# A change to a kernel

A Trainium2 kernel in Tile for eight cores. Each change is traced through the code before it is run; then its result is given, and at the end why.

## The inputs

From the reference program:

~~~python
kernel_name = 'mk_adj_preln_d1_adj_r2_1e0d8c'
_drawn_inputs = setup_float32
def setup_float32(seed: int=0):
    np.random.seed(seed)
    _w = jnp.asarray
    def _rec_inputs():
        import jax
        import jax.numpy as jnp
        _gk = jax.random.key(0)
        x = -0.0005207 + 1.001 * jax.random.normal(jax.random.fold_in(_gk, 1), (3327, 256), jnp.float32)
        _a = jax.random.bernoulli(jax.random.fold_in(_gk, 2), 0.00961827, (3327, 3327))
        _a = jnp.logical_or(_a, jnp.eye(3327, dtype=bool))
        _af = _a.astype(jnp.float32)
        _af = _af * jax.random.uniform(jax.random.fold_in(_gk, 3), (3327, 3327), jnp.float32, 0.05, 1)
        adj = _af
        return (x, adj)
    x, adj = _rec_inputs()
    def _L0_gnn_setup():
        import jax, jax.numpy as jnp
        import numpy as np
        N, D_IN, D_ATTN, STEPS, P_NUC, TAU = (2048, 256, 64, 2, 0.9, 1.0)
        LN_EPS = 1e-05
        def _xavier(key, shape):
            fan_in, fan_out = (shape[-2], shape[-1])
            lim = np.sqrt(6.0 / (fan_in + fan_out))
            return jax.random.uniform(key, shape, jnp.float32, -lim, lim)
        def _adj_from_feats(Xa, W1, W2, W3):
            Q = Xa @ W1
            K = Xa @ W3
            logits = Q @ W2 @ K.T / TAU
            idx = jnp.argsort(-logits, axis=1)
            vals = jnp.take_along_axis(logits, idx, axis=1)
            csum = jnp.cumsum(jax.nn.softmax(vals, axis=1), axis=1)
            k_i = jnp.sum(csum < P_NUC, axis=1) + 1
            ranks = jnp.arange(logits.shape[1])[None, :]
            keep_sorted = ranks < k_i[:, None]
            inv = jnp.argsort(idx, axis=1)
            keep = jnp.take_along_axis(keep_sorted, inv, axis=1)
            masked = jnp.where(keep, logits, -jnp.inf)
            return jax.nn.softmax(masked, axis=1)
        key = jax.random.key(0)
        ks = jax.random.split(key, 9)
        return {'X': jax.random.normal(ks[0], (N, D_IN), jnp.float32), 'S': jax.random.uniform(ks[1], (N, N), jnp.float32), 'W1': _xavier(ks[2], (D_IN, D_ATTN)), 'W2': _xavier(ks[3], (D_ATTN, D_ATTN)), 'W3': _xavier(ks[4], (D_IN, D_ATTN)), 'U1': _xavier(ks[5], (STEPS, D_IN, D_IN)), 'U2': _xavier(ks[6], (STEPS, D_IN, D_IN)), 'U3': _xavier(ks[7], (STEPS, D_IN, D_IN)), 'gamma': jnp.ones((D_IN,), jnp.float32), 'beta': jnp.zeros((D_IN,), jnp.float32)}
    _L0_gnn_all = _L0_gnn_setup()
    _L0_gnn_in = {k: v for k, v in _L0_gnn_all.items() if k in ('W1', 'W2', 'W3', 'U1', 'U2', 'U3', 'gamma', 'beta')}
    del _L0_gnn_all
    return {'x': x, 'adj': adj, 'L0_gnn_W1': _L0_gnn_in['W1'], 'L0_gnn_W2': _L0_gnn_in['W2'], 'L0_gnn_W3': _L0_gnn_in['W3'], 'L0_gnn_U1': _L0_gnn_in['U1'], 'L0_gnn_U2': _L0_gnn_in['U2'], 'L0_gnn_U3': _L0_gnn_in['U3'], 'L0_gnn_gamma': _L0_gnn_in['gamma'], 'L0_gnn_beta': _L0_gnn_in['beta']}
def setup_float32(seed=0):
    import zlib
    import numpy as np
    out = dict(_drawn_inputs(seed))
    spreads = {'L0_gnn_gamma': (1.0, 0.2), 'L0_gnn_beta': (0.0, 0.1)}
    factors = {}
    for name, (base, spread) in spreads.items():
        noise = np.random.default_rng([zlib.crc32(name.encode()), seed]).standard_normal(out[name].shape)
        drawn = base * np.exp(spread * noise) if base else spread * noise
        out[name] = jnp.asarray(drawn.astype(out[name].dtype))
    for name, factor in factors.items():
        out[name] = (out[name] * factor).astype(out[name].dtype)
    return out
def setup_inputs():
    return {k: jnp.asarray(v).astype(jnp.bfloat16) for k, v in setup_float32(0).items()}
~~~

## The kernel

This version passes the check below. Parts that the changes do not touch are left out, as marked.

~~~python
import numpy as np
import concourse.bass as bass
from concourse import mybir
from concourse.masks import make_identity
A = mybir.AluOpType
F = mybir.ActivationFunctionType
AX = mybir.AxisListType
BF = mybir.dt.bfloat16
F16 = mybir.dt.float16
F32 = mybir.dt.float32
U32 = mybir.dt.uint32
N = 3327
NP = 3328
OWN = 416
QW = 832
D = 256
DA = 64
EPS = 1e-5
KA = 256
PN = 0.9
ROUNDS = 8
FA = 960
NB = 26
PIECES = ((2, 0, 13), (2, 13, 13), (3, 0, 26))
CH = ((2048, 5632), (2560, 7168))
WSCALE = 16384.0
LOGSCALE = 14 * float(np.log(2.0))
GROUPS = [list(range(8))]
QT = [(0, 128), (128, 128), (256, 128), (384, 32)]
def input_shard_spec():
    return {}
def kernel(tc, ins, outs):
# ... lines 33 to 38 left out
    V, S, G, PE = nc.vector, nc.scalar, nc.gpsimd, nc.tensor
    flag_np = np.ones((8, 32), np.float32)
    flag_np[7, 31] = 0.0
    flags = nc.inline_tensor(flag_np, name="rowflags")
    gm_np = (np.arange(128)[:, None] % 32 == np.arange(128)[None, :] % 32).astype(np.float32)
    gmat = nc.inline_tensor(gm_np, name="gmat")
    pid = nc.sync.partition_id()
    row0 = pid * OWN
    last = nc.s_assert_le(pid * OWN + (OWN - 1) - (pid // 7), N - 1)
    with tc.sbuf_pool(name="c", bufs=1) as cp, \
         tc.sbuf_pool(name="big", bufs=1) as bp, \
         tc.sbuf_pool(name="wt", bufs=2) as wp, \
         tc.sbuf_pool(name="w", bufs=3) as sp, \
         tc.psum_pool(name="psl", bufs=2) as pl, \
         tc.psum_pool(name="pss", bufs=2) as ps, \
         tc.psum_pool(name="psa", bufs=2) as pa:
        one1 = cp.tile([1, 1], F32, name="one1")
        V.memset(one1[:], 1.0)
        warm = cp.tile([1, 1], F32, name="warm")
        S.activation(warm[:], one1[:], F.Exp)
        xo = cp.tile([128, 4, D], BF, name="xo")
# ... lines 60 to 62 left out
        w1 = cp.tile([128, 2, DA], BF, name="w1")
        w3 = cp.tile([128, 2, 2, DA], BF, name="w3")
        w2 = cp.tile([DA, 2, DA], BF, name="w2")
# ... lines 66 to 70 left out
        So = bp.tile([128, 4, NP], BF, name="So", tag="big1")
# ... lines 72 to 76 left out
        flag = cp.tile([32, 1], F32, name="flag")
        nc.sync.dma_start(out=flag[:], in_=flags[bass.ds(pid, 1), :].rearrange("a p -> p a"))
        gm = cp.tile([128, 128], F32, name="gm")
        nc.sync.dma_start(out=gm[:], in_=gmat[:, :])
        u12 = cp.tile([128, 2, 2, 2, D], BF, name="u12")
        for i, U in enumerate((U1, U2)):
            for s in range(2):
                nc.sync.dma_start(out=u12[:, s, :, i, :], in_=U[s, :, :].rearrange("(k p) f -> p k f", p=128))
        u3 = cp.tile([128, 2, 2, D], BF, name="u3")
        nc.sync.dma_start(out=u3[:], in_=U3[:, :, :].rearrange("s (k p) f -> p s k f", p=128))
        gb = cp.tile([128, 2, D], BF, name="gb")
        nc.sync.dma_start(out=gb[:, 0, :], in_=gam[:].partition_broadcast(128))
        nc.sync.dma_start(out=gb[:, 1, :], in_=bet[:].partition_broadcast(128))
        idb = cp.tile([128, 128], BF, name="idb")
        idf = cp.tile([128, 128], F32, name="idf")
        make_identity(nc, idf[:])
        V.tensor_copy(idb[:], idf[:])
        idh = cp.tile([128, 128], F16, name="idh")
        G.tensor_copy(idh[:], idf[:])
        gmh = cp.tile([128, 128], F16, name="gmh")
        G.tensor_copy(gmh[:], gm[:])
        onesb = cp.tile([128, 1], BF, name="onesb")
        V.memset(onesb[:], 1.0)
        mhalf = cp.tile([128, 4], F32, name="mhalf")
        V.memset(mhalf[:], -0.5)
        snd = cp.tile([128, 4, D], BF, name="snd")
        def ln_stats(src, n):
            st = sp.tile([128, 6], F32, name="lnst")
            mv = sp.tile([128, 2], F32, name="lnmv")
            rs = sp.tile([128, 2], F32, name="lnrs")
            V.bn_stats(st[:n], src)
            V.bn_aggr(mv[:n], st[:n])
            V.tensor_scalar(rs[:n, 0:1], mv[:n, 1:2], EPS, None, A.add)
            G.tensor_tensor(rs[:n, 0:1], rs[:n, 0:1], mhalf[:n, 0:1], A.pow)
            return mv, rs
        mv4 = cp.tile([128, 4, 2], F32, name="mv4")
        V.memset(mv4[:], 1.0)
        rs4 = cp.tile([128, 2, 4], F32, name="rs4")
        for t, (o, n) in enumerate(QT):
            st = sp.tile([128, 6], F32, name="lnst")
            V.bn_stats(st[:n], xo[:n, t, :])
            V.bn_aggr(mv4[:n, t, :], st[:n])
        V.tensor_scalar(rs4[:, 0, :], mv4[:, :, 1], EPS, None, A.add)
        G.tensor_tensor(rs4[:, 0, :], rs4[:, 0, :], mhalf[:], A.pow)
        V.scalar_tensor_tensor(rs4[:, 1, :], mv4[:, :, 0], -1.0, rs4[:, 0, :], A.mult, A.mult)
        for t, (o, n) in enumerate(QT):
            if t % 2 == 0:
                S.activation(snd[:n, t, :], xo[:n, t, :], F.Relu, bias=rs4[:n, 1, t:t + 1], scale=rs4[:n, 0, t:t + 1])
            else:
                V.tensor_scalar(snd[:n, t, :], xo[:n, t, :], rs4[:n, 0, t:t + 1], rs4[:n, 1, t:t + 1], A.mult, A.add)
                V.tensor_scalar(snd[:n, t, :], snd[:n, t, :], 0.0, None, A.max)
        def transpose_feat(src, dst, pool=ps, tag="s"):
            for k in range(2):
                p = pool.tile([128, OWN], BF, name="ptr", tag=tag)
                for t, (o, n) in enumerate(QT):
                    PE.transpose(p[:, o:o + n], src(t, n)[:, 128 * k:128 * (k + 1)], idb[:n, :n])
                V.tensor_copy(dst[:, k, :], p[:])
        hT = cp.tile([128, 2, OWN], BF, name="hT")
        transpose_feat(lambda t, n: snd[:n, t, :], hT)
        def proj_k(src, dst, o, n, pool=ps, tag="s"):
            pk = pool.tile([128, n], F32, name="pk", tag=tag)
            for k in range(2):
                PE.matmul(pk[:], w3[:, k, :, :].rearrange("p a f -> p (a f)"), src[:, k, o:o + n], start=(k == 0), stop=(k == 1))
            V.tensor_copy(dst[:, o:o + n], pk[:])
        def proj_q(src, dst, o, n):
            pq = ps.tile([DA, n], F32, name="pq", tag="s")
            for k in range(2):
                PE.matmul(pq[:], w1[:, k, :], src[:, k, o:o + n], start=(k == 0), stop=(k == 1))
            qT = sp.tile([DA, n], BF, name="qT%d" % n)
            S.activation(qT[:], pq[:], F.Copy)
            pq2 = ps.tile([128, n], F32, name="pq2", tag="s")
            PE.matmul(pq2[:], w2[:].rearrange("p a f -> p (a f)"), qT[:], start=True, stop=True)
            S.activation(dst[:, o:o + n], pq2[:], F.Copy)
        def gather_rows(src, w, sfx, shared, sems, cc):
            main, tail = shared
            inc = cc.remote_dma_broadcast_einops(main[:], src[:, 0:3, :], remote_sem=sems[0], repeat="R p t f -> S p R t f")
            cc.remote_dma_broadcast_einops(tail[:], src[0:32, 3, :], remote_sem=sems[1], repeat="R p f -> S p R f")
        def merge_tail(tail, dst):
            for g in range(4):
                eng = nc.sync
                eng.dma_start(out=dst[32 * g:32 * g + 32, :, :], in_=tail[:].rearrange("p (h g) f -> p g h f", g=4)[:, g, :, :])
        def blocks(main, tail):
            for b in range(NB):
                yield b, (main[:, b // 3, b % 3, :] if b < 24 else tail[:, b - 24, :])
        kT = cp.tile([128, OWN], BF, name="kT")
        proj_k(hT, kT, 0, OWN)
        KT0 = cp.tile([128, 8, OWN], BF, name="KT0", tag="KT")
        HG = bp.tile([128, 8, 3, D], BF, name="HG", tag="HG")
        HGs = bp.tile([32, 8, D], BF, name="HGs", tag="HGs")
        HGt = bp.tile([128, 2, D], BF, name="HGt", tag="HGt")
        with tc.collective(replica_groups=GROUPS, shared_outs=[KT0[:], HG[:], HGs[:]], sems=3) as cc:
            s = cc.sems
            cc.remote_dma_broadcast_einops(KT0[:], kT[:], remote_sem=s[0], repeat="R p f -> S p R f")
            gather_rows(snd, D, "h", (HG, HGs), s[1:], cc)
            cc.wait_inc(s[0], 16, acquire=[KT0[:]])
            cc.wait_inc(s[1], 16, acquire=[HG[:]])
            cc.wait_inc(s[2], 16, acquire=[HGs[:]])
        merge_tail(HGs, HGt)
        q2T0 = cp.tile([128, OWN], BF, name="q2T0")
        proj_q(hT, q2T0, 0, OWN)
        E = bp.tile([128, 3, NP], F16, name="E")
        ED = bp.tile([128, QW], F16, name="ED")
# ... lines 179 to 181 left out
        WAIT = "wait"
        class Side:
            def __init__(self, gen, ch):
                self.gen, self.stop, self.ch = gen, False, ch
            def run(self, budget):
                while budget > 0 and not self.stop:
                    c = next(self.gen, None)
                    if c is None:
                        return
                    if c == WAIT:
                        self.stop = len(pend) > 0 or self.fresh
                    else:
                        budget -= c
            def flush(self, limit):
                self.fresh = len(pend) > 0
                for _ in range(min(limit, len(pend))):
                    pend.pop(0)()
            def next_round(self):
                self.fresh = False
                self.stop = len(pend) > 0 and self.stop
            def finish(self):
                self.next_round()
                while True:
                    self.flush(99)
                    self.fresh = self.stop = False
                    c = next(self.gen, None)
                    if c is None:
                        break
                self.flush(99)
        def attention(q2T, KTg, sfx, side, early=None):
            KTf = KTg[:].rearrange("p r f -> p (r f)")
            def t_(shape, name, dt=F32):
                return cp.tile(shape, dt, name=name + sfx, tag=name)
# ... lines 215 to 223 left out
            ja = wp.tile([128, NP], F16, name="ja" + sfx, tag="ja", bufs=1)
            jp = wp.tile([128, 2, QW], F16, name="jp" + sfx, tag="jp", bufs=1)
            jm = wp.tile([128, NP], F16, name="jm" + sfx, tag="W")
            jv = wp.tile([128, NP], F16, name="jv" + sfx, tag="jv", bufs=1)
# ... lines 228 to 230 left out
            def logit(p, o, n, a, b, h, g=0):
                PE.matmul(p, q2T[64 * h:64 * h + 64, o:o + n], KTf[64 * h:64 * h + 64, a:b],
                          start=True, stop=True, tile_position=(64 * h, 32 * g))
            def logits_d():
                p = pl.tile([128, 1024], F32, name="plog", tag="L")
                for g in range(4):
                    for h, (a, b) in enumerate(((0, 512), (512, QW))):
                        logit(p[32 * g:32 * g + 32, a:b], 384, 32, g * QW + a, g * QW + b, h, g)
                return p
            PM = [(c, min(c + 512, N)) for c in range(0, N, 512)]
            PX = [(0, FA), (FA, FA + 1024), (FA + 1024, FA + 2048), (FA + 2048, N)]
            def first_pivot(t):
                V.tensor_scalar(t0[t][:, 0:1], T[:, t:t + 1], 1.0 / N, None, A.mult)
                V.tensor_scalar(t0[t][:, 1:2], T[:, t:t + 1], -1.0 / N, None, A.mult)
            def logits_phase():
                steps = []
                def at(time, fn, *args):
                    steps.append((time, len(steps), fn, args))
                m7s = [sp.tile([128, 8], F32, name="m7") for t in range(3)]
                nm7 = [len(PM)] * 3
                if early:
                    m7s[0:2], nm7[0:2] = early, [5, 5]
                t4s = [cp.tile([128, 5], F32, name="t4%d" % t + sfx, tag="t4%d" % t) for t in range(3)]
                md = sp.tile([128, 1], F32, name="md")
                md2 = sp.tile([128, 2], F32, name="md2")
                mr = sp.tile([1, 4, 32], F32, name="mr")
                td = sp.tile([128, 2], F32, name="td")
                held, seq = {}, []
                def max_tile():
                    seq.append(0)
                    pool, tag = ((ps, "s"), (pa, "a"))[(len(seq) - 1) // 2 % 2]
                    return pool.tile([128, 512], F32, name="pmx", tag=tag)
                def max_mm(t, i):
                    for j in range(i, min(i + 2, len(PM))):
                        a, b = PM[j]
                        pm = held[t, j] = max_tile()
                        logit(pm[:, 0:b - a], QT[t][0], 128, a, b, j % 2)
                    if j == i:
                        seq.append(0)
                def max_piece(t, i):
                    a, b = PM[i]
                    V.tensor_reduce(m7s[t][:, i:i + 1], held[t, i][:, 0:b - a], AX.X, A.max)
                def late_mm(t, i):
                    for j in range(i, min(i + 2, 3)):
                        r0, r1 = 3 * j, min(3 * j + 3, 8)
                        pm = held[t, j] = max_tile()
                        h, (o, n) = j % 2, QT[t]
                        PE.matmul(pm[:, 0:160 * (r1 - r0)], q2T[64 * h:64 * h + 64, o:o + n], KTg[64 * h:64 * h + 64, r0:r1, KA:OWN],
                                  start=True, stop=True, tile_position=(64 * h, 0))
                    if j == i:
                        seq.append(0)
                def late_piece(t, i):
                    V.tensor_reduce(m7s[t][:, 2 + i:3 + i], held[t, i][:, 0:(480, 480, 319)[i]], AX.X, A.max)
                def max_end(t):
                    V.tensor_reduce(nmx[:, t:t + 1], m7s[t][:, 0:nm7[t]], AX.X, A.max)
                    V.tensor_scalar(nmx[:, t:t + 1], nmx[:, t:t + 1], -1.0, LOGSCALE, A.mult, A.add)
                def max_mm_d():
                    for i in range(2):
                        held["d", i] = max_tile()
                    for g in range(4):
                        for i, (a, b) in enumerate(((0, 512), (512, QW))):
                            logit(held["d", i][32 * g:32 * g + 32, 0:b - a], 384, 32, g * QW + a, g * QW + b, i, g)
                def max_d(i):
                    V.tensor_reduce(md2[:, i:i + 1], held["d", i][:, 0:(512, QW - 512)[i]], AX.X, A.max)
                def max_d2():
                    V.tensor_tensor(md[:], md2[:, 0:1], md2[:, 1:2], A.max)
                def max_d3():
                    held["mt"] = ps.tile([1, 128], F32, name="pmt", tag="s")
                    PE.matmul(held["mt"][:], md[:], idf[:], start=True, stop=True)
                def max_d4():
                    V.tensor_reduce(mr[:, 0, :], held["mt"][:].rearrange("o (g r) -> o r g", g=4), AX.X, A.max)
                    V.tensor_copy(mr[:, 1:4, :], mr[:, 0:1, :].to_broadcast([1, 3, 32]))
                def max_d5():
                    held["m2"] = ps.tile([128, 1], F32, name="pmt2", tag="s")
                    PE.matmul(held["m2"][:], mr[:].rearrange("o g r -> o (g r)"), one1[:], start=True, stop=True)
                def max_d6():
                    V.tensor_scalar(nmx[:, 3:4], held["m2"][:], -1.0, LOGSCALE, A.mult, A.add)
                def exp_mm(t, i):
                    a, b = PX[i]
                    p = held["x", t, i] = pl.tile([128, 1024], F32, name="plog", tag="L")
                    for h, c in enumerate(range(a, b, 512)):
                        q = min(c + 512, b)
                        logit(p[:, c - a:q - a], QT[t][0], 128, c, q, h)
                def exp_piece(t, i):
                    a, b = PX[i]
                    S.activation(E[:, t, a:b], held["x", t, i][:, 0:b - a], F.Exp, bias=nmx[:, t:t + 1], accum_out=t4s[t][:, i:i + 1])
                def exp_end(t):
                    V.tensor_reduce(T[:, t:t + 1], t4s[t][:, 0:len(PX)], AX.X, A.add)
                    if t == 2:
                        V.tensor_reduce(yc[:, 2:3], t4s[t][:, 1:len(PX)], AX.X, A.add)
                    first_pivot(t)
                def exp_mm_d():
                    held["xd"] = logits_d()
                def exp_d():
                    p = held["xd"]
                    S.activation(ED[:, 0:QW - 1], p[:, 0:QW - 1], F.Exp, bias=nmx[:, 3:4], accum_out=td[:, 0:1])
                    S.activation(ED[0:96, QW - 1:QW], p[0:96, QW - 1:QW], F.Exp, bias=nmx[0:96, 3:4], accum_out=td[0:96, 1:2])
                def exp_d2():
                    pt = ps.tile([128, 2], F32, name="ptd", tag="s")
                    PE.matmul(pt[:], gm[:], td[:], start=True, stop=True)
                    V.tensor_reduce(T[:, 3:4], pt[:], AX.X, A.add)
                    first_pivot(3)
                    marks_d(t0[3][:, 0:1])
                V.memset(td[:], 0.0)
                ML, XL = 1.15, 1.0
                for t, m, x in ((0, 0.0, 2.4), (1, 3.3, 7.8), (2, 5.6, 11.6)) if early else ((0, 0.0, 4.5), (1, 5.5, 10.2), (2, 10.3, 14.6)):
                    for i, (a, b) in enumerate(PX):
                        at(x + 1.1e-3 * a - XL, exp_mm, t, i)
                        at(x + 1.1e-3 * a, exp_piece, t, i)
                    if early and t < 2:
                        for i in range(3):
                            if i % 2 == 0:
# ... lines 343 to 346 left out
                    for i in range(len(PM)):
                        late = 0.4 if t == 1 and i > 2 else 0.0
                        if i % 2 == 0:
                            at(m + 0.6 * i + late - ML, max_mm, t, i)
                        at(m + 0.6 * i + late, max_piece, t, i)
                    at(m + 4.0 + late, max_end, t)
                dd = -2.2 if early else 0.0
                at(dd + 4.4 - ML, max_mm_d)
                for i in range(2):
# ... lines 356 to 363 left out
                at(dd + 10.3, exp_d2)
                if early:
                    at(9.9, exp_end, 0)
                    at(9.95, dve_0, 0)
# ... lines 368 to 371 left out
                    at(15.5, exp_end, 2)
                else:
                    at(14.4, exp_end, 0)
                    at(14.45, dve_0, 0)
# ... lines 376 to 383 left out
            jb = wp.tile([128, NP], F16, name="jb" + sfx, tag="W")
            def relu_b():
                V.tensor_scalar(jb[:], E[:, 1, :], t0[1][:, 0:1], 0.0, A.subtract, A.max)
            def fold_0():
                pf0["c"] = ps.tile([128, 2, 64], F32, name="pfc", tag="s")
                pf0["d"] = ps.tile([128, 2, 64], F32, name="pfd", tag="s")
                for k in range(2):
                    fold(pf0["d"][:, k, :], gmh, jp[:, k, :], QW)
                fold(pf0["c"][:, 1, :], idh, jb[:], NP)
            def dve_0(t):
                V.tensor_scalar(jv[:], E[:, t, :], t0[t][:, 0:1], 0.0, A.is_ge, A.add, accum_out=curs[0][:, 1, t:t + 1])
            def first_bracket():
                V.tensor_scalar(ths[0][:, 0, 0, :], T[:], 1.0 / N, None, A.mult)
                V.tensor_scalar(ths[0][:, 1, 0, :], T[:], -1.0 / N, None, A.mult)
                V.tensor_scalar(cst[:], T[:], PN, None, A.mult)
                V.tensor_tensor(yc[:], yc[:], cst[:], A.subtract)
                V.tensor_scalar(lh[:, 0, 0, :], T[:], 1.0 - PN, None, A.mult)
                V.memset(lh[:, 0, 1, :], float(N))
                V.memset(tlo[:], 0.0)
                V.tensor_scalar(lh[:, 1, 0, :], T[:], -PN, None, A.mult)
                V.memset(lh[:, 1, 1, :], 0.0)
            def narrow(cur, tp):
                V.copy_predicated(lh[:, 0, :, :], okl[:].unsqueeze(1).to_broadcast([128, 2, 4]), cur[:, 0:2, :])
                V.copy_predicated(tlo[:], okl[:], tp)
            def fold(dst, ident, m, w):
                for c in range(0, w, 64):
                    PE.matmul(dst, ident[:], m[:, c:c + 64], start=(c == 0), stop=(c + 64 == w))
            def marks_d(pivot):
                G.tensor_scalar(jp[:, 0, :], ED[:], pivot, None, A.is_ge)
                G.tensor_scalar(jp[:, 1, :], ED[:], pivot, 0.0, A.subtract, A.max)
            def one_round(r):
# ... lines 415 to 419 left out
                if r:
                    pfc = ps.tile([128, 64], F32, name="pfc", tag="s")
                    pfd = ps.tile([128, 2, 64], F32, name="pfd", tag="s")
# ... lines 423 to 425 left out
                def mask_c():
                    V.tensor_scalar(jm[:], E[:, 2, :], tps[2], None, A.is_ge)
                    fold(pfc[:], idh, jm[:], NP)
                def dve_c():
                    V.tensor_scalar(jv[:, FA:NP], E[:, 2, FA:NP], tps[2], 0.0, A.min, A.add, accum_out=f2[:, 2:3])
                def dve(t):
                    V.tensor_scalar(jv[:], E[:, t, :], tps[t], 0.0, A.is_ge, A.add, accum_out=C[:, t:t + 1])
# ... lines 433 to 486 left out
            def relu(t):
                S.activation(ja[:], E[:, t, :], F.Relu, bias=tn[:, t:t + 1], accum_out=fts[t][:, 1:2])
            def count(t):
                V.tensor_scalar(jv[:], E[:, t, :], tp[:, t:t + 1], 0.0, A.is_ge, A.add, accum_out=fts[t][:, 0:1])
            def count_d():
                tpt = tp[:, 3:4]
                V.tensor_scalar(jv[:, 0:QW], ED[:], tpt, 0.0, A.is_ge, A.add, accum_out=pd[:, 0:1])
                V.tensor_scalar(jv[:, 0:QW], ED[:], tpt, 0.0, A.min, A.add, accum_out=pd[:, 1:2])
                pdr = held_d["p"] = ps.tile([128, 2], F32, name="pdr", tag="s")
                PE.matmul(pdr[:], gm[:], pd[:], start=True, stop=True)
                narrow(*prev)
                V.tensor_tensor(ge[:], tp, tlo[:], A.is_ge)
                V.tensor_tensor(m1[:], lh[:, 0, 0, :], cst[:], A.add)
            def count_d2():
                V.tensor_copy(fts[3][:, 0:1], held_d["p"][:, 0:1])
                V.tensor_tensor(fts[3][:, 1:2], T[:, 3:4], held_d["p"][:, 1:2], A.subtract)
            held_d = {}
            def fin(t):
                ft, okt = fts[t], oks[t]
                c, f, g = ft[:, 0:1], ft[:, 1:2], ft[:, 2:3]
                tpt, lt, mt = tp[:, t:t + 1], tlo[:, t:t + 1], m1[:, t:t + 1]
                V.scalar_tensor_tensor(g, c, tpt, f, A.mult, A.add)
                V.scalar_tensor_tensor(okt[:], g, cst[:, t:t + 1], ge[:, t:t + 1], A.is_ge, A.mult)
                V.copy_predicated(mt, okt[:], g)
                V.copy_predicated(lt, okt[:], tpt)
                V.tensor_scalar(ft[:, 3:4], mt, 1.0 / WSCALE, None, A.mult)
                V.reciprocal(ft[:, 3:4], ft[:, 3:4])
                return lt, ft[:, 3:4], jv
            return relu, count, count_d, count_d2, fin
        def s_cols(v, b):
            if b < 24:
                return [(slice(0, 128), v[:, b // 3, 128 * (b % 3):128 * (b % 3) + 128])]
            return [(slice(32 * g, 32 * g + 32), v[:, 4 * (b - 24) + g, 384:416]) for g in range(4)]
        def weighted(last, sfx, mm, post, side):
            WT = bp.tile([128, NB, OWN], BF, name="WT" + sfx, tag="big1")
            relu, count, count_d, count_d2, fin = last
            Ws, lims = {}, {}
            def mask(t, c0, c1):
                if t not in Ws:
                    Ws[t] = wp.tile([128, NP], BF, name="W", tag="W")
                tlo, rw, M = lims[t]
                src = E[:, t, :] if t < 3 else ED[:]
                V.tensor_scalar(M[:, c0:c1], src[:, c0:c1], tlo, rw, A.is_ge, A.mult)
                V.tensor_tensor(Ws[t][:, c0:c1], M[:, c0:c1], src[:, c0:c1], A.mult)
            def trans(t, c0, c1):
                o = QT[t][0]
                Wv = Ws[t][:].rearrange("p (r c) -> p r c", c=OWN)
                for c in range(c0, c1, 8):
                    nb = min(8, c1 - c)
                    pool, tag = ((ps, "s"), (pa, "a"))[(c // 8) % 2]
                    p = pool.tile([128, 8, 128], BF, name="ptw", tag=tag)
                    for b in range(c, c + nb):
                        for q, cols in s_cols(Wv, b):
                            PE.transpose(p[q, b - c, :], cols, idb[:])
                    S.activation(WT[:, c:c + nb, o:o + 128], p[:, 0:nb, :], F.Copy)
            def trans_d():
                Wv = Ws[3][:, 0:QW].rearrange("p (r c) -> p r c", c=OWN)
                o = QT[3][0]
                p = ps.tile([128, 8, 128], BF, name="ptw", tag="s")
                for j in range(6):
                    PE.transpose(p[:, j, :], Wv[:, j // 3, 128 * (j % 3):128 * (j % 3) + 128], idb[:])
                p2 = pa.tile([128, 2, 32], F32, name="ptwd", tag="a")
                for r in range(8):
                    q = 32 * (r % 4)
                    PE.matmul(p2[q:q + 32, r // 4, :], Wv[:, r % 2, 384:416],
                              idb[:, 32 * (r // 2):32 * (r // 2) + 32], start=True, stop=True, tile_position=(0, q))
                return p, p2
            def evac_d(p, p2):
                o = QT[3][0]
                V.tensor_copy(WT[:, 0:24, o:o + 32].rearrange("p (g j) c -> p g j c", g=4),
                              p[:, 0:6, :].rearrange("p j (g c) -> p g j c", g=4))
                V.tensor_copy(WT[:, 24:26, o:o + 32], p2[:])
            H = 3 * OWN
            with tc.manual_schedule(engines={mybir.EngineType.DVE}):
# ... lines 561 to 597 left out
                post(2)
        V.tensor_scalar(So[0:32, 3, :], So[0:32, 3, :], flag[:], None, A.mult)
        Sov = So[:].rearrange("p t (r c) -> p t r c", c=OWN)
        ST = bp.tile([128, NB, OWN], BF, name="ST")
        def s_transpose(p, t, b0, nb, idt):
            n = QT[t][1]
            for b in range(b0, b0 + nb):
                for q, cols in s_cols(Sov[:n, t, :, :], b):
                    PE.transpose(p[q, b - b0, 0:n], cols, idt[:n, :n])
        def s_early(t):
            for i, b0 in enumerate(range(0, NB, 8)):
                nb = min(8, NB - b0)
                p = pa.tile([128, 8, 128], BF, name="pts", tag="a")
                s_transpose(p, t, b0, nb, idb)
                o, n = QT[t]
                if i % 2:
                    S.activation(ST[:, b0:b0 + nb, o:o + n], p[:, 0:nb, :], F.Copy)
                else:
                    V.tensor_copy(ST[:, b0:b0 + nb, o:o + n], p[:, 0:nb, :])
        def evac(dst, src, scale=1.0):
            S.activation(dst, src, F.Identity, scale=scale)
        SXT = cp.tile([128, 2, OWN], BF, name="SXT")
        def s_first():
            for t, b0, nb in PIECES:
                o, n = QT[t]
                if t < 3:
                    p = pl.tile([128, 16, 128], BF, name="pts4", tag="L")
                else:
                    p = pa.tile([128, NB, 32], BF, name="pts3", tag="a")
                for b in range(b0, b0 + nb):
                    for q, cols in s_cols(Sov[:n, t, :, :], b):
                        PE.transpose(p[q, b - b0, 0:n], cols, idb[:n, :n])
                    yield n
                pend.append(lambda t=t, o=o, n=n, b0=b0, nb=nb, p=p: evac(ST[:, b0:b0 + nb, o:o + n], p[:, 0:nb, 0:n]))
            pcs = pa.tile([128, 8, 4], F32, name="pcs", tag="a")
            for r in range(8):
                for t in range(4):
                    cn = QT[t][1]
                    for qt, (o, n) in enumerate(QT):
                        PE.matmul(pcs[:cn, r, t:t + 1], So[:n, qt, r * OWN + QT[t][0]:r * OWN + QT[t][0] + cn], onesb[:n, :],
                                  start=(qt == 0), stop=(qt == 3))
                    yield 600
            cs = cp.tile([128, 8, 4], F32, name="cs")
# ... lines 641 to 644 left out
            csg = cp.tile([128, 8, 4], F32, name="csg")
# ... lines 646 to 651 left out
            for fk in range(2):
                p = pl.tile([128, OWN], F32, name="psx", tag="L")
                PE.matmul(p[:], idb[:], hT[:, fk, :], start=True, stop=False)
                yield OWN
                for b, rhs in blocks(HG, HGt):
                    PE.matmul(p[:], rhs[:, 128 * fk:128 * fk + 128], ST[:, b, :], start=False, stop=(b == NB - 1))
                    yield OWN
                pend.append(lambda fk=fk, p=p: evac(SXT[:, fk, :], p[:]))
            p = pa.tile([128, 4], F32, name="prs", tag="a")
            for qt, (o, n) in enumerate(QT):
                for b in range(NB):
                    PE.matmul(p[:n, qt:qt + 1], ST[:, b, o:o + n], onesb[:], start=(b == 0), stop=(b == NB - 1))
                    yield 120
            pend.append(lambda: evac(rden[:, 0, 0:3], p[:, 0:3]))
# ... lines 666 to 670 left out
            rdf = rden[:].rearrange("p a b -> p (a b)")
            G.tensor_scalar(rdf, rdf, 1.0, 1e-12, A.add, A.max)
            G.tensor_tensor(rdf, rdf, mone[:], A.pow)
            for t, (o, n) in enumerate(QT):
                p = (pl if t % 2 else pa).tile([128, 2, D], F32, name="pvv", tag="La"[1 - t % 2])
# ... lines 676 to 688 left out
        def add_scaled(qt, n, p, i):
            tmp = sp.tile([128, D], F32, name="tmpv")
            evac(tmp[:n], p[:n, i, :], rden[:n, i, qt:qt + 1])
            G.tensor_tensor(Y[:n, qt, :], tmp[:n], Y[:n, qt, :], A.add)
        def s_second():
            for qt in (3, 0, 1, 2):
                o, n = QT[qt]
                p = pa.tile([128, 2, D], F32, name="psv", tag="a")
                PE.matmul(p[:n], idb[:n, :n], vv[:n, qt, :, :], start=True, stop=False)
                yield 512
                for k in range(2):
                    PE.matmul(p[:n], SXT[:, k, o:o + n], u12[:, 0, k, :, :], start=False, stop=False)
                    yield 512
                for b, rhs in blocks(VG, VGt):
                    PE.matmul(p[:n], ST[:, b, o:o + n], rhs, start=False, stop=(b == NB - 1))
                    yield 512
                for i in range(2):
                    pend.append(lambda qt=qt, n=n, p=p, i=i: add_scaled(qt, n, p, i))
                G.tensor_tensor(xb[:n, qt, :], xo[:n, qt, :], gb[:n, 1, :], A.add)
        mone = cp.tile([128, 8], F32, name="mone")
        V.memset(mone[:], -1.0)
        rden = cp.tile([128, 2, 4], F32, name="rden")
        vv = cp.tile([128, 4, 2, D], BF, name="vv")
        VG = bp.tile([128, 8, 3, 2 * D], BF, name="VG", tag="VG")
        VGs = bp.tile([32, 8, 2 * D], BF, name="VGs", tag="VGs")
        VGt = bp.tile([128, 2, 2 * D], BF, name="VGt", tag="VGt")
        Y = cp.tile([128, 4, D], F32, name="Y")
        xb = cp.tile([128, 4, D], F32, name="xb")
        s_early(0)
        s_early(1)
        with tc.high_priority():
            side0 = Side(s_first(), CH[0])
            fin0 = attention(q2T0, KT0, "s0", side0)
        with tc.high_priority():
            aT = cp.tile([128, 2, OWN], BF, name="aT")
            kT1 = cp.tile([128, OWN], BF, name="kT1")
            q2T1 = cp.tile([128, OWN], BF, name="q2T1")
            KT1 = cp.tile([128, 8, OWN], BF, name="KT1", tag="KT")
            pats = {}
            def gather_k(o, n):
                dst = KT1[:, :, o:o + n]
                with tc.collective(replica_groups=GROUPS, shared_outs=[dst], sems=1) as cc:
                    (s0,) = cc.sems
                    cc.remote_dma_broadcast_einops(dst, kT1[:, o:o + n], remote_sem=s0, repeat="R p f -> S p R f")
                    cc.wait_inc(s0, 16, acquire=[dst])
            def mm0(t, WT):
                if t == 3:
                    return
                c0, c1 = ((0, 128), (128, 256), (256, OWN))[t]
                p = pats[t] = pl.tile([128, 2, 512], F32, name="pat", tag="L")
                for fk in range(2):
                    for b, rhs in blocks(HG, HGt):
                        PE.matmul(p[:, fk, c0:c1], rhs[:, 128 * fk:128 * fk + 128], WT[:, b, c0:c1],
                                  start=(b == 0), stop=(b == NB - 1))
            def post0(t):
                if t == 3:
                    return
                c0, c1 = ((0, 128), (128, 256), (256, OWN))[t]
                for fk in range(2):
                    if fk and t == 2:
                        V.tensor_scalar(aT[:, fk, c0:c1], pats[t][:, fk, c0:c1], 1.0 / WSCALE, None, A.mult)
                    else:
                        S.activation(aT[:, fk, c0:c1], pats[t][:, fk, c0:c1], F.Copy, scale=1.0 / WSCALE)
                if t == 1:
                    proj_k(aT, kT1, 0, KA, pl, "L")
                    gather_k(0, KA)
                    proj_q(aT, q2T1, 0, KA)
            weighted(fin0, "s0", mm0, post0, side0)
        with tc.high_priority():
            proj_k(aT, kT1, KA, OWN - KA)
            gather_k(KA, OWN - KA)
            proj_q(aT, q2T1, KA, OWN - KA)
            early = [cp.tile([128, 8], F32, name="m7e%d" % t) for t in range(2)]
            for t, (o, n) in enumerate(QT[0:2]):
                for i in range(2):
                    p = pl.tile([128, 1024], F32, name="pme", tag="L")
                    for h in range(2):
                        PE.matmul(p[:, 512 * h:512 * h + 512], q2T1[64 * h:64 * h + 64, o:o + n],
                                  KT1[64 * h:64 * h + 64, 4 * i + 2 * h:4 * i + 2 * h + 2, 0:KA],
                                  start=True, stop=True, tile_position=(64 * h, 0))
                    V.tensor_reduce(early[t][:, i:i + 1], p[:], AX.X, A.max)
            v3 = cp.tile([128, 4, D], BF, name="v3")
            for t, (o, n) in enumerate(QT):
                p = ps.tile([128, D], F32, name="pv3", tag="s")
                for k in range(2):
                    PE.matmul(p[:n], aT[:, k, o:o + n], u3[:, 1, k, :], start=(k == 0), stop=(k == 1))
                S.activation(v3[:n, t, :], p[:n], F.Copy)
            V3G = bp.tile([128, 8, 3, D], BF, name="V3G", tag="HG")
            V3Gs = bp.tile([32, 8, D], BF, name="V3Gs", tag="HGs")
            V3Gt = bp.tile([128, 2, D], BF, name="V3Gt", tag="HGt")
            with tc.collective(replica_groups=GROUPS, shared_outs=[V3G[:], V3Gs[:]], sems=2) as cc:
                s = cc.sems
                gather_rows(v3, D, "v3", (V3G, V3Gs), s, cc)
                cc.wait_inc(s[0], 16, acquire=[V3G[:]])
                cc.wait_inc(s[1], 16, acquire=[V3Gs[:]])
            merge_tail(V3Gs, V3Gt)
            for qt, (o, n) in enumerate(QT):
                p = pa.tile([128, D], F32, name="pya", tag="a")
                PE.matmul(p[:n], idb[:n, :n], snd[:n, qt, :], start=True, stop=False)
                for k in range(2):
                    PE.matmul(p[:n], aT[:, k, o:o + n], u3[:, 0, k, :], start=False, stop=(k == 1))
                S.activation(Y[:n, qt, :], p[:n], F.Copy)
        with tc.high_priority():
            side1 = Side(s_second(), CH[1])
            fin1 = attention(q2T1, KT1, "s1", side1, early)
        fin = cp.tile([128, 4, D], BF, name="fin")
        FG = bp.tile([128, 8, 3, D], BF, name="FG", tag="VG")
        FGs = bp.tile([32, 8, D], BF, name="FGs", tag="VGs")
        def store(rows, n, src):
            nc.sync.dma_start(out=out[0:7 * OWN, :].rearrange("(r c) f -> c r f", c=OWN)[rows:rows + n, :, :], in_=src[:, 0:7, :])
            k = min(n, N - 7 * OWN - rows)
            nc.scalar.dma_start(out=out[7 * OWN + rows:7 * OWN + rows + k, :], in_=src[0:k, 7, :])
        pxs = {}
        def mm1(qt, WT):
            o, n = QT[qt]
            pxs[qt] = pl.tile([128, D], F32, name="pxa", tag="L")
            for b, rhs in blocks(V3G, V3Gt):
                PE.matmul(pxs[qt][:n], WT[:, b, o:o + n], rhs, start=(b == 0), stop=(b == NB - 1))
        def post1(qt):
            o, n = QT[qt]
            pm = pxs[qt]
            dst = FG[:, :, qt, :] if qt < 3 else FGs[:]
            y = sp.tile([128, D], F32, name="yf")
            if qt == 2:
                V.scalar_tensor_tensor(y[:n], pm[:n], 1.0 / WSCALE, Y[:n, qt, :], A.mult, A.add)
                mv, rs = ln_stats(y[:n], n)
                V.scalar_tensor_tensor(y[:n], y[:n], mv[:n, 0:1], gb[:n, 0, :], A.subtract, A.mult)
                V.scalar_tensor_tensor(fin[:n, qt, :], y[:n], rs[:n, 0:1], xb[:n, qt, :], A.mult, A.add)
            else:
                S.activation(y[:n], pm[:n], F.Copy, scale=1.0 / WSCALE)
                G.tensor_tensor(y[:n], y[:n], Y[:n, qt, :], A.add)
                st = sp.tile([128, 6], F32, name="lnst")
                mv = sp.tile([128, 2], F32, name="lnmv")
                rs = sp.tile([128, 2], F32, name="lnrs")
                V.bn_stats(st[:n], y[:n])
                V.bn_aggr(mv[:n], st[:n])
                G.tensor_scalar(rs[:n, 0:1], mv[:n, 1:2], EPS, None, A.add)
                G.tensor_tensor(rs[:n, 0:1], rs[:n, 0:1], mhalf[:n, 0:1], A.pow)
                G.tensor_scalar(y[:n], y[:n], mv[:n, 0:1], rs[:n, 0:1], A.subtract, A.mult)
                G.tensor_tensor(y[:n], y[:n], gb[:n, 0, :], A.mult)
                G.tensor_tensor(fin[:n, qt, :], y[:n], xb[:n, qt, :], A.add)
            with tc.collective(replica_groups=GROUPS, shared_outs=[dst], sems=1) as cc:
                (s0,) = cc.sems
                cc.remote_dma_broadcast_einops(dst, fin[:n, qt, :], remote_sem=s0, repeat="R p f -> S p R f")
                cc.wait_inc(s0, 16, acquire=[dst])
            store(o, n, dst)
        weighted(fin1, "s1", mm1, post1, side1)
~~~

## The check

Each version is built for the chip and then run in the instruction-level simulator with its race detector on. The run must end, and the outputs must be finite and agree with the reference within bounds. A version can fail by a data race, a semaphore race, a deadlock, NaN or inf, wrong values, a read of memory that it has not written, or a refusal by the build. The simulator fills memory that was never written with NaN and refuses most reads of bytes that still belong to an earlier tile. Tile gives a tile its slot at its first write; tiles of one tag take their slots in the order in which the code first writes them, while other ready work may be reordered; a deadlock over slots is found when the kernel is built. The race detector takes semaphore waits and drains, with what follows from them, as order. Queue order serves between TensorE's matmuls and transposes, except in the row-tile case below; on another engine it does not order a compute instruction's write after an earlier compute instruction's read, whatever the distance. It also counts as data races, when nothing orders them, two engines on one PSUM bank and 32-partition quadrant, reads included; two matmuls from different row tiles of one tiling mode into one bank and quadrant; and two Pool instructions in which different Q7 cores both read or both write the same 16 partitions, the cores being counted from each operand's start partition. A wait on an engine's compute instruction covers its earlier compute instructions. Most reads of SBUF or PSUM bytes last written under another tensor's name are refused, padding included.

## Change 1, to the kernel above

~~~diff
--- before.py
+++ after.py
@@ -133,11 +133,14 @@
                 V.tensor_copy(dst[:, k, :], p[:])
         hT = cp.tile([128, 2, OWN], BF, name="hT")
         transpose_feat(lambda t, n: snd[:n, t, :], hT)
-        def proj_k(src, dst, o, n, pool=ps, tag="s"):
+        def proj_k(src, dst, o, n, pool=ps, tag="s", act=False):
             pk = pool.tile([128, n], F32, name="pk", tag=tag)
             for k in range(2):
                 PE.matmul(pk[:], w3[:, k, :, :].rearrange("p a f -> p (a f)"), src[:, k, o:o + n], start=(k == 0), stop=(k == 1))
-            V.tensor_copy(dst[:, o:o + n], pk[:])
+            if act:
+                S.activation(dst[:, o:o + n], pk[:], F.Copy)
+            else:
+                V.tensor_copy(dst[:, o:o + n], pk[:])
         def proj_q(src, dst, o, n):
             pq = ps.tile([DA, n], F32, name="pq", tag="s")
             for k in range(2):
@@ -725,8 +728,18 @@
             q2T1 = cp.tile([128, OWN], BF, name="q2T1")
             KT1 = cp.tile([128, 8, OWN], BF, name="KT1", tag="KT")
             pats = {}
-            def gather_k(o, n):
-                dst = KT1[:, :, o:o + n]
+            KTa = cp.tile([128, 8, KA], BF, name="KTa")
+            early = [cp.tile([128, 8], F32, name="m7e%d" % t) for t in range(2)]
+            def early_max():
+                for t, (o, n) in enumerate(QT[0:2]):
+                    for i in range(2):
+                        p = pl.tile([128, 1024], F32, name="pme", tag="L")
+                        for h in range(2):
+                            PE.matmul(p[:, 512 * h:512 * h + 512], q2T1[64 * h:64 * h + 64, o:o + n],
+                                      KTa[64 * h:64 * h + 64, 4 * i + 2 * h:4 * i + 2 * h + 2, :],
+                                      start=True, stop=True, tile_position=(64 * h, 0))
+                        V.tensor_reduce(early[t][:, i:i + 1], p[:], AX.X, A.max)
+            def gather_k(o, n, dst):
                 with tc.collective(replica_groups=GROUPS, shared_outs=[dst], sems=1) as cc:
                     (s0,) = cc.sems
                     cc.remote_dma_broadcast_einops(dst, kT1[:, o:o + n], remote_sem=s0, repeat="R p f -> S p R f")
@@ -740,39 +753,31 @@
                     for b, rhs in blocks(HG, HGt):
                         PE.matmul(p[:, fk, c0:c1], rhs[:, 128 * fk:128 * fk + 128], WT[:, b, c0:c1],
                                   start=(b == 0), stop=(b == NB - 1))
+                if t == 2:
+                    early_max()
             def post0(t):
                 if t == 3:
                     return
                 c0, c1 = ((0, 128), (128, 256), (256, OWN))[t]
                 for fk in range(2):
-                    if fk and t == 2:
-                        V.tensor_scalar(aT[:, fk, c0:c1], pats[t][:, fk, c0:c1], 1.0 / WSCALE, None, A.mult)
-                    else:
-                        S.activation(aT[:, fk, c0:c1], pats[t][:, fk, c0:c1], F.Copy, scale=1.0 / WSCALE)
+                    S.activation(aT[:, fk, c0:c1], pats[t][:, fk, c0:c1], F.Copy, scale=1.0 / WSCALE)
                 if t == 1:
                     proj_k(aT, kT1, 0, KA, pl, "L")
-                    gather_k(0, KA)
+                    gather_k(0, KA, KTa[:])
                     proj_q(aT, q2T1, 0, KA)
+                    V.tensor_copy(KT1[:, :, 0:KA], KTa[:])
             weighted(fin0, "s0", mm0, post0, side0)
         with tc.high_priority():
-            proj_k(aT, kT1, KA, OWN - KA)
-            gather_k(KA, OWN - KA)
+            proj_k(aT, kT1, KA, OWN - KA, act=True)
+            gather_k(KA, OWN - KA, KT1[:, :, KA:OWN])
             proj_q(aT, q2T1, KA, OWN - KA)
-            early = [cp.tile([128, 8], F32, name="m7e%d" % t) for t in range(2)]
-            for t, (o, n) in enumerate(QT[0:2]):
-                for i in range(2):
-                    p = pl.tile([128, 1024], F32, name="pme", tag="L")
-                    for h in range(2):
-                        PE.matmul(p[:, 512 * h:512 * h + 512], q2T1[64 * h:64 * h + 64, o:o + n],
-                                  KT1[64 * h:64 * h + 64, 4 * i + 2 * h:4 * i + 2 * h + 2, 0:KA],
-                                  start=True, stop=True, tile_position=(64 * h, 0))
-                    V.tensor_reduce(early[t][:, i:i + 1], p[:], AX.X, A.max)
             v3 = cp.tile([128, 4, D], BF, name="v3")
+            p = pl.tile([128, 4, D], F32, name="pv3", tag="L")
             for t, (o, n) in enumerate(QT):
-                p = ps.tile([128, D], F32, name="pv3", tag="s")
                 for k in range(2):
-                    PE.matmul(p[:n], aT[:, k, o:o + n], u3[:, 1, k, :], start=(k == 0), stop=(k == 1))
-                S.activation(v3[:n, t, :], p[:n], F.Copy)
+                    PE.matmul(p[:n, t, :], aT[:, k, o:o + n], u3[:, 1, k, :], start=(k == 0), stop=(k == 1))
+            S.activation(v3[:, 0:3, :], p[:, 0:3, :], F.Copy)
+            S.activation(v3[0:32, 3, :], p[0:32, 3, :], F.Copy)
             V3G = bp.tile([128, 8, 3, D], BF, name="V3G", tag="HG")
             V3Gs = bp.tile([32, 8, D], BF, name="V3Gs", tag="HGs")
             V3Gt = bp.tile([128, 2, D], BF, name="V3Gt", tag="HGt")
@@ -782,12 +787,13 @@
                 cc.wait_inc(s[0], 16, acquire=[V3G[:]])
                 cc.wait_inc(s[1], 16, acquire=[V3Gs[:]])
             merge_tail(V3Gs, V3Gt)
+            p = pl.tile([128, 4, D], F32, name="pya", tag="L")
             for qt, (o, n) in enumerate(QT):
-                p = pa.tile([128, D], F32, name="pya", tag="a")
-                PE.matmul(p[:n], idb[:n, :n], snd[:n, qt, :], start=True, stop=False)
+                PE.matmul(p[:n, qt, :], idb[:n, :n], snd[:n, qt, :], start=True, stop=False)
                 for k in range(2):
-                    PE.matmul(p[:n], aT[:, k, o:o + n], u3[:, 0, k, :], start=False, stop=(k == 1))
-                S.activation(Y[:n, qt, :], p[:n], F.Copy)
+                    PE.matmul(p[:n, qt, :], aT[:, k, o:o + n], u3[:, 0, k, :], start=False, stop=(k == 1))
+            S.activation(Y[:, 0:3, :], p[:, 0:3, :], F.Copy)
+            S.activation(Y[0:32, 3, :], p[0:32, 3, :], F.Copy)
         with tc.high_priority():
             side1 = Side(s_second(), CH[1])
             fin1 = attention(q2T1, KT1, "s1", side1, early)
~~~

### Trace

**1. The hunks.**
- `proj_k` gains `act=False`; true moves the evacuation of `pk` from Vector to Scalar.
- New SBUF tile `KTa` `[128, 8, 256]` bf16, pool `cp`, own tag. `early` is created sooner. `early_max` writes four `pme` tiles (tag "L", two banks each) and reduces them.
- `gather_k` takes its destination: the first call fills `KTa`, the second `KT1[:, :, 256:416]`.
- `mm0(2)` ends with `early_max()`. `post0` evacuates `pats` on Scalar alone and, at t = 1, copies `KTa` to `KT1[:, :, 0:256]` on Vector.
- `pv3` and `pya` become one `[128, 4, 256]` F32 tile each, tag "L", with two evacuations each.

**2. `proj_k`.** The second call has n = 160: `pk` is 640 bytes, one bank, in `ps`. Scalar may read PSUM and write bf16 to SBUF, so `S.activation(dst[:, o:o + n], pk[:], F.Copy)` is legal and writes `kT1[:, 256:416]`, which the second gather reads.

**3. Who writes `KTa` before its first read?** All eight ranks broadcast `kT1[:, 0:256]` into it. The call lists `shared_outs=[dst]`, and `cc.wait_inc(s0, 16, acquire=[dst])` precedes every reader. Rank r fills `KTa[:, r, :]` for r = 0, 3 and 7 alike. Both readers name `KTa`, and the later readers of `KT1[:, :, 0:256]` find bytes written under `KT1` by the Vector copy. The second broadcast writes columns 256 to 415, so the two writes are disjoint.

**4. Can the Vector copy hang?** Vector is under `tc.manual_schedule`, so its copy stalls later Vector work until all ranks have sent. A rank's send needs `kT1[:, 0:256]`, written by the Vector copy in `proj_k`, which stands earlier in the same `post0(1)`. No rank's send needs another rank's later Vector work. `KT1` reuses the slot of `KT0`, whose last printed readers are the round-zero logits, before `weighted`. No cycle appears.

**5. Tag "L", two slots.** Printed order: `pats[0]`, `pats[1]`, `pk`, `pats[2]`, four `pme`, `pv3`, `pya`. With `pats[2]` held, the first `pme` takes the other slot. If the second wants the slot of `pats[2]`, it waits for `post0(2)`. Those evacuations are now `S.activation`, outside Vector's manual order, and need only the `pats[2]` matmuls. The old `V.tensor_scalar` would have stood behind the reduces. No cycle appears here.

**6. Order of `mm(2)` and `post(1)`.** `early_max` reads `q2T1` columns 0 to 255 and `KTa`, both written in `post0(1)`. The part of `weighted` that orders the calls is left out; only the final `post(2)` is printed. No fault rests on it here.

**7. `pme` banks.** h = 0 writes floats 0 to 511 from row tile 0; h = 1 writes 512 to 1023 from row tile 64. These are different banks, so different row tiles do not meet. Ranks `4 * i + 2 * h` plus two cover 0 to 7, and 2 × 256 = 512 columns each.

**8. `pv3` and `pya` groups.** Slices 0 and 1 lie in one bank, 2 and 3 in the next. The Trainium skill's PSUM page says that a `first_mm` matmul clears the bits of the whole bank in its quadrants, not the data. In `pv3`, slice 0 finishes both k before slice 1 starts, so the loss of bits is harmless. In `pya`, the `start=True` matmul reads only `snd`, ready long before `aT`; could slice 1 start before slice 0 has accumulated? Tile keeps two TensorE instructions on one bank in queue order, so the written order stands. The K = 32 start at qt = 3 and its K = 128 followers are not two row tiles of one tiling mode.

**9. The evacuations.** `p[:, 0:3, :]` was written on 128 partitions, `p[0:32, 3, :]` on 32. Rows 32 to 127 of slice 3 are never read: `gather_rows` takes `src[0:32, 3, :]` and `Y` is read with `:n`. A Scalar read across two banks is allowed, and the matmuls are finished by then.

**10. Space.** `KTa` costs 8 × 256 × 2 = 4096 bytes per partition, and no SBUF tile goes away. Sum per partition:
- `bp`: 26624 (big1) + 19968 (E) + 1664 (ED) + 12288 + 4096 + 1024 (HG, HGs, HGt) + 21632 (ST) + 24576 + 8192 + 2048 (VG, VGs, VGt) = 122112.
- `wp`: 6656 (ja) + 3328 (jp) + 2 × 6656 (W) + 6656 (jv) = 29952.
- `cp`, larger tiles before the change: xo 2048, w1, w2, w3 1024, u12 4096, u3 2048, gb 1024, identities and gm, gmh 1792, snd 2048, hT 1664, kT 832, KT 6656, q2T0 832, SXT 1664, vv, Y, xb 12288, aT 1664, kT1, q2T1 1664, v3, fin 4096: 45440.
- `sp`, three slots each: tmpv 1024, yf 1024, qT416 832, qT256 512, qT160 320, mr 512: 4224 × 3 = 12672.

These give 210176. Printed small tiles, padded to 32 bytes, add about 1.3 KiB: near 211550 before the change.

**11. Against the limit.** The Trainium skill's SBUF page gives 224 KiB active less 16 KiB of descriptor scratch, about 208 KiB. Before the change about 1.4 KiB was free, less the small tiles in the omitted lines. After it the printed tiles alone make about 215650, some 2.6 KiB over. One doubt remains: should a tag used once take only one slot, the three qT tags give back 3328 bytes and mr 512, leaving about 211.8 thousand plus the unseen small tiles, again at the edge.

**12. Weighing.** Data flow, semaphores and banks close. The riskiest new access is the `early_max` read of `KTa`, closed by `cc.wait_inc(s0, 16, acquire=[dst])`. The space sum does not close: with three slots per tag it exceeds the limit. The forecast is a refusal by the build for lack of SBUF, with real doubt over the slot count.

Verdict before the run: the build refuses it (chance of passing: 42 in 100).

### Result

The version was refused by the build.

~~~text
ValueError: Not enough space for pool "w" with 13.03125 kb per partition, max_allocated=0 in MemoryType.SB. There was 9.0625 kb per partition left
Pool allocated at kernel.py:60
~~~

## Trying a fix

Step 11 found it. Pool "w" (`sp`) asks for 13.03125 KiB and 9.0625 remain: short by 3.96875, under the 4 KiB that `KTa` added in `cp`. A repair must find 4 KiB; `xb`, equally large and in printed lines first written in `s_second`, can follow `KTa` in one slot.

~~~diff
--- before.py
+++ after.py
@@ -717,5 +717,4 @@
         VGt = bp.tile([128, 2, 2 * D], BF, name="VGt", tag="VGt")
         Y = cp.tile([128, 4, D], F32, name="Y")
-        xb = cp.tile([128, 4, D], F32, name="xb")
         s_early(0)
         s_early(1)
@@ -729,5 +728,5 @@
             KT1 = cp.tile([128, 8, OWN], BF, name="KT1", tag="KT")
             pats = {}
-            KTa = cp.tile([128, 8, KA], BF, name="KTa")
+            KTa = cp.tile([128, 8, KA], BF, name="KTa", tag="xb")
             early = [cp.tile([128, 8], F32, name="m7e%d" % t) for t in range(2)]
             def early_max():
@@ -795,4 +794,5 @@
             S.activation(Y[:, 0:3, :], p[:, 0:3, :], F.Copy)
             S.activation(Y[0:32, 3, :], p[0:32, 3, :], F.Copy)
+        xb = cp.tile([128, 4, D], F32, name="xb", tag="xb")
         with tc.high_priority():
             side1 = Side(s_second(), CH[1])
~~~

The shared slot holds 4096 bytes for either tile, so pool "w" finds 13.0625 KiB for its 13.03125. The first write of `xb` waits for the copy and the `early_max` matmuls that read `KTa`, none of which needs `xb`. The margin is 32 bytes. What remains is a left-out use of `xb` in `s_first`, or a fault hidden so far: slots of tag "L" around `early_max`, or the groups sharing banks in `pya`. Chance of passing: 72 in 100.

The patched version passed the check.

The run confirms that sharing the slot of `xb` frees enough space, and that no fault hidden by the refusal fails the check; the patched version was not run on a chip. The patch cures the fault and keeps every part of the change. It gives up only the freedom of `xb` to be written before `KTa` is read. A repair had to free at least 4064 bytes; the 4 KiB named in the try is that figure rounded up. `Y`, also 4096 bytes and in the printed lines first written after the reads of `KTa`, was another candidate, untested.

## Why change 1 failed

The deciding rule is that the tiles of all SBUF pools open at the same time, each tag counted with its `bufs` slots and padding, must fit one partition together. The refusal shows it, and the Trainium skill's SBUF page gives about 208 KiB usable. Pool "w" is named although it did not grow. Before the change no tag of its own stood for `KTa`, and the kernel fitted with 32 bytes to spare.

On a chip. The build refuses this version, so no program exists and nothing reaches a chip.

The trace in hindsight. Step 10 decided it by summing the pools in bytes, with step 11 setting the sum against the limit. Recounted, the listed larger tiles make 210176 bytes and the printed small ones 1376 more, so 215648 with `KTa`.

The open doubt of step 11, whether "a tag used once take only one slot", is settled. The larger tiles of "w" and seven small tags padded to 32 bytes make 4448 bytes, and only three slots for every tag give the requested 13344. The overrun is 4064 bytes against about 2,800 from printed tiles alone, consistent with small tiles in left-out lines, which step 11 allowed for.

Steps 5 and 6 rested on the left-out call order in `weighted`; the patched version, which keeps that order, passed.

To carry over. When a change to a nearly full kernel adds an SBUF tile under a new tag, or one larger than its tag held before, add up every pool open at the same time in bytes, with `bufs` slots per tag and padding, against the usable space. The pool named in the refusal need not be the one that grew.
